# A change to a kernel

A Trainium2 kernel in raw Bass. Each change is traced through the code before it is run; then its result is given, and at the end why.

## The inputs

From the reference program:

~~~python
kernel_name = 'mk_gnn_preln_d4_gnn_r16_56ef97'
~~~

The reference program's inputs, by name, type and shape:

~~~text
x: float32 [3125, 128]
src: int32 [100000]
dst: int32 [100000]
edge_weight: float32 [100000]
L0_gnn_W_msg: float32 [2, 256, 256]
L0_gnn_b_msg: float32 [2, 256]
L0_gnn_W_ih: float32 [2, 384, 256]
L0_gnn_W_hh: float32 [2, 384, 128]
L0_gnn_b_ih: float32 [2, 384]
L0_gnn_b_hh: float32 [2, 384]
L1_gnn_W: float32 [128, 128]
L1_gnn_b: float32 [128]
L2_gnn_W_src: float32 [128, 128]
L2_gnn_b_src: float32 [128]
L2_gnn_W_dst: float32 [128, 128]
L2_gnn_b_dst: float32 [128]
L2_gnn_W_v: float32 [128, 128]
L2_gnn_b_v: float32 [128]
L3_gnn_W1: float32 [128, 128]
L3_gnn_b1: float32 [128]
L3_gnn_W_self: float32 [128, 128]
L3_gnn_W_neigh: float32 [128, 128]
L3_gnn_b_sage: float32 [128]
L3_gnn_W2: float32 [128, 128]
L3_gnn_b2: float32 [128]
~~~

## The kernel

This version passes the check below. Parts that the changes do not touch are left out, as marked.

~~~python
import concourse.bass as bass
from concourse import mybir
from contextlib import ExitStack
N = 3125
E = 100000
P = 128
F = 128
NBR = -(-N // P)
NB = 28
NG = NB // 4
TAIL = N - (NBR - 1) * P
TILE = 128
CT = 4
CE = CT * TILE
# ... lines 15 to 17 left out
EB = 7
TR = EB * P
FULL = E // TILE
REST = E - FULL * TILE
# ... lines 22 to 24 left out
WIN = 256
NT = -(-E // TILE)
NW = NT // 2
NCH = 7
CW = 512
MC = NCH * CW
X0 = N
PADC = MC - 1
ORDER = [6, 0, 1, 2, 3, 4, 5]
FIRST = [0, 1, 2, 3, 4, 5, 6]
AEV = [2, 1, 3, 4, 5, 6, 7]
GRP = [(b, min(4, NBR - b)) for b in range(0, NBR, 4)]
NQ = NCH * len(GRP)
NTL = NCH * NBR
# ... lines 39 to 49 stand in the diff
    ctx = ExitStack()
    with ctx:
        def sb(name, shape, dt=f32):
            return ctx.enter_context(nc.sbuf_tensor(name, shape, dt))
        def sem(name):
            return ctx.enter_context(nc.semaphore(name))
        def dram(name, shape, dt=f32):
            return nc.dram_tensor(name, shape, dt).ap()
        cut_d = dram("cut_d", (TR * TILE,), bf16)
        wsum_d = dram("wsum_d", (TR * TILE, 1))
        adj_d = dram("adj_d", (ADJ + NT * TILE, 2))
        cnt_d = dram("cnt_d", (NCH, P, NBR, CW), bf16)
        row_d = dram("row_d", (3, 2, TR * TILE), bf16)
        tab_sv = dram("tab_sv", (NBR * P, 2 * F))
        tab_d = dram("tab_d", (NBR * P, F))
        seg_d = dram("seg_d", (TR * TILE,), bf16)
        run_d = dram("run_d", (NC * CE + NB * P, F))
        run_z = run_d.rearrange("(p k e) f -> p k (e f)", p=P, e=7)
        frac_d = dram("frac_d", (NC * CE, 2 * F))
        X = sb("X", [P, NBR, F])
# ... lines 70 to 72 left out
        V = sb("V", [P, NB, F])
        HTx = sb("HTx", [P, NB * P + 1])
        HT = HTx[:, 0:NB * P]
# ... lines 76 to 86 left out
        bq = sb("bq", [96, 3 * P])
        bq3 = sb("bq3", [96, 3 * P], bf16)
        ident = sb("ident", [P, P])
        ones = sb("ones", [P, P])
        dst_i, src_i, w_t, dst_f = (VT[:, k * TR:(k + 1) * TR].rearrange("p (b e) -> p b e", e=TILE) for k in range(4))
        dst_i, src_i = dst_i.bitcast(i32), src_i.bitcast(i32)
        src_e = sb("src_e", [P, TR])
        head_e = sb("head_e", [P, TR])
        prev_i = sb("prev_i", [P, EB], i32)
        prev_f = sb("prev_f", [P, EB])
        zero = sb("zero", [P, TILE], bf16)
        masks = sb("masks", [P, 3, EB, TILE], bf16)
        keep_t, cut_t, seg_t = (masks[:, k, :, :] for k in range(3))
        onesb = sb("onesb", [P, TILE], bf16)
        identb = sb("identb", [P, P], bf16)
        nident = sb("nident", [P, P])
        tfirst_i = sb("tfirst_i", [P, EB], i32)
# ... lines 104 to 120 left out
        tails = HTx[0:1, 0:2 * TR].rearrange("p (u t) -> p u t", u=2)
        carry = HTx[0:1, 2 * TR:3 * TR + 1]
        cprev = sb("cprev", [P, EB])
# ... lines 124 to 131 left out
        G = sb("G", [P, R, CT, 2 * F])
        mring = sb("mring", [P, R, CE], bf16)
        ST = sb("ST", [P, 2, CE])
        OSF = sb("OSF", [P, 2, CT, 2 * F])
        OS = OSF[:, :, :, 0:F]
        RB = sb("RB", [P, 2 * CE + 1])
# ... lines 138 to 140 left out
        DN = HT[:, 0:2 * CE].rearrange("p (s e) -> p s e", s=2)
        sring = HT[:, 2 * CE:4 * CE].bitcast(bf16).rearrange("p (s e) -> p s e", s=R)
        M2 = sb("M2", [P, 2, 2, 512])
        Ee, NV = M2[:, 0, :, :], M2[:, 1, :, :]
        big = G[:, :, :, :].rearrange("p a b c -> p (a b c)")
# ... lines 146 to 151 left out
        EV = big[:, 0:2 * 4 * 256].rearrange("p (s k c) -> p s k c", s=2, c=256)
        TF = M2[:, :, :, :].rearrange("p a b c -> p (a b c)")[:, 0:EB * F].rearrange("p (b f) -> p b f", f=F)
        vf = V[:, :, :].rearrange("p b c -> p (b c)")
        P_t = V[:, 0:EB, :]
        lead = V[:, EB:2 * EB, :]
        head_t = V[:, 2 * EB:3 * EB, :]
        S_t = V[:, 3 * EB:4 * EB, :]
        m2 = M2[:, :, :, :].rearrange("p a b c -> p (a b c)")
        src_f, first_t = (m2[:, k * TR:(k + 1) * TR].rearrange("p (b e) -> p b e", e=TILE) for k in range(2))
        src_n = src_e[:, :].bitcast(i32)
# ... lines 162 to 168 stand in the diff
        adj = big[:, 0:4 * 2 * CW].rearrange("p (s c u) -> p s c u", s=4, u=2)
        resid = big[:, 0:NBR * F].rearrange("p (b f) -> p b f", f=F)
        onehot = m2.bitcast(bf16).rearrange("p (s k c) -> p s k c", s=2, c=CW)
        degb = big[:, 0:NBR * P]
        dst_t, prev_t, col_t, tmp_t, sel = vf[:, 0:784], vf[:, 784:784 + 785], vf[:, 1570:1570 + 784], vf[:, 2356:2356 + 784], vf[:, 3140:3140 + P]
        pay = D01[:, :, :].rearrange("p a b -> p (a b)")[:, 0:4 * NW].rearrange("p (w k u) -> p w k u", k=2, u=2)
        mk = masks[:, :, :, :].rearrange("p a b c -> p (a b c)")
        xsp = mk[:, 0:3 * CW].rearrange("p (m k f) -> p m k f", m=3, f=F)
        xdr = mk[:, 3 * CW:4 * CW].rearrange("p (k f) -> p k f", f=F)
        xcol_i = ST[:, :, :].rearrange("p a b -> p (a b)")[:, 0:784].bitcast(i32)
        rb = RB[:, :]
        xcols, xdeg = rb[:, 0:CW], rb[:, CW:2 * CW]
        osf = OSF[:, :, :, :].rearrange("p a b c -> p (a b c)").bitcast(bf16)
        ring = [osf[:, 0:2048], osf[:, 2048:4096], ST[:, :, :].rearrange("p a b -> p (a b)").bitcast(bf16),
                mring[:, :, :].rearrange("p a b -> p (a b)")]
        PS = ctx.enter_context(nc.psum_tensor("PS", [P, 8, 512], f32))
# ... lines 185 to 201 left out
        rowt = sem("rowt")
        rowsd = sem("rowsd")
        rowst = sem("rowst")
        rld = [sem(f"rld{k}") for k in range(4)]
        eqd = sem("eqd")
        prod = sem("prod")
        wrl = sem("wrl")
        summed = sem("summed")
# ... lines 210 to 231 left out
        nstep = sem("nstep")
        tr = sem("tr")
# ... lines 234 to 275 left out
        runz = sem("runz")
        bqz = sem("bqz")
        bqld = sem("bqld")
        bqd = sem("bqd")
        hdld = sem("hdld")
        prep2 = sem("prep2")
        keyed = sem("keyed")
# ... lines 283 to 305 left out
        def _(sp):
            sp.wait_ge(cleared, 4)
            for tile, name in ((src_i, "src"), (dst_i, "dst"), (w_t, "edge_weight")):
                nfull = FULL // P
                sp.dma_start(tile[:, 0:nfull, :], a[name][0:nfull * P * TILE].rearrange("(b p e) -> p b e", p=P, e=TILE)).then_inc(eld, 16)
                sp.dma_start(tile[0:FULL - nfull * P, nfull, :], a[name][nfull * P * TILE:FULL * TILE].rearrange("(p e) -> p e", e=TILE)).then_inc(eld, 16)
                sp.dma_start(tile[FULL - nfull * P:FULL - nfull * P + 1, nfull, 0:REST], a[name][FULL * TILE:E].rearrange("(o e) -> o e", o=1)).then_inc(eld, 16)
            whole = E // TR
            sp.dma_start(w_row[0:whole, :], a["edge_weight"][0:whole * TR].rearrange("(p e) -> p e", e=TR)).then_inc(wrl, 16)
            sp.dma_start(w_row[whole:whole + 1, 0:E - whole * TR], a["edge_weight"][whole * TR:E].rearrange("(o e) -> o e", o=1)).then_inc(wrl, 16)
            def fill(j):
                sp.dma_start(adj_d[j * SZ:(j + 1) * SZ, :].rearrange("(p k c) u -> p k (c u)", p=P, c=CW),
                             rb[:, 0:2 * CW].unsqueeze(1).to_broadcast([P, NBR, 2 * CW])).then_inc(fsem[j], 16)
            sp.wait_ge(zeroed, 1)
            fill(ORDER[0])
            for k, j in enumerate(ORDER):
                if k + 1 < NCH:
                    fill(ORDER[k + 1])
                if k + 2 == NCH:
                    ends = a["dst"][0:(NW - 1) * WIN].rearrange("(w e) -> w e", e=WIN)
                    for i, (p0, w0, n) in enumerate(((1, 0, 127), (0, 127, 128), (0, 255, 128), (0, 383, NW - 1 - 383))):
                        sp.dma_start(hd_i[p0:p0 + n, i:i + 1], ends[w0:w0 + n, WIN - 1:WIN], allow_slow_non_contiguous=True).then_inc(hdld, 16)
                    ends = a["dst"][0:FULL * TILE].rearrange("(t e) -> t e", e=TILE)
                    sp.dma_start(prev_i[1:P, 0:1], ends[0:P - 1, TILE - 1:TILE], allow_slow_non_contiguous=True).then_inc(prevld, 16)
                    sp.dma_start(prev_i[:, 1:EB - 1], ends[P - 1:(EB - 1) * P - 1, TILE - 1:TILE].rearrange("(b p) o -> p (b o)", p=P), allow_slow_non_contiguous=True).then_inc(prevld, 16)
# ... lines 331 to 344 stand in the diff
            def cnt_load(q):
                j, (b0, nb) = ORDER[q // len(GRP)], GRP[q % len(GRP)]
                sp.dma_start(ring[q % 4][:, 0:nb * CW].rearrange("p (b c) -> p b c", c=CW), cnt_d[j, :, b0:b0 + nb, :]).then_inc(cld[q % 4], 16)
            def cnt_store(q):
                j, (b0, nb) = FIRST[q // len(GRP)], GRP[q % len(GRP)]
                sp.wait_ge(cvt, (q // len(GRP)) * NBR + b0 + nb)
                sp.dma_start(cnt_d[j, :, b0:b0 + nb, :], ring[q % 4][:, 0:nb * CW].rearrange("p (b c) -> p b c", c=CW)).then_inc(cnst[q % 4], 16)
            def unzip_pass():
                sp.wait_ge(summed, NP)
# ... lines 354 to 379 left out
            def att_pass():
                sp.wait_ge(segst, 16)
                def load(h, c):
                    at = bass.ds(c * CE, CE)
                    sp.dma_start(GZ[:, h, :, :], run_d[at, :].rearrange("(k e) f -> e k f", e=TILE)).then_inc(gld[h], 16)
                    sp.dma_start(mring[:, h, :], cut_d[at].partition_broadcast(P)).then_inc(gld[h], 16)
                    sp.dma_start(sring[:, h, :], seg_d[at].partition_broadcast(P)).then_inc(gld[h], 16)
                def store(q, c):
                    sp.wait_ge(ev, c + 1)
                    sp.dma_start(frac_d[bass.ds(c * CE, CE), :].rearrange("(k e) f -> e k f", e=TILE), OSF[:, q, :, :]).then_inc(odma[q], 16)
# ... lines 390 to 414 left out
            sp.wait_ge(tfg, 16 * EB)
            at_tiles = run_d[0:NC * CE, :].rearrange("(t e) f -> t (e f)", e=TILE)[:, 0:F]
# ... lines 417 to 425 left out
            sp.dma_start(out[0:(NBR - 1) * P, :].rearrange("(j p) f -> p j f", p=P), X[:, 0:NBR - 1, :]).then_inc(zsem, 16)
            sp.dma_start(out[(NBR - 1) * P:N, :], X[0:TAIL, NBR - 1, :]).then_inc(zsem, 16)
            sp.wait_ge(zsem, 32)
        @block.gpsimd
        def _(pool):
            pool.memset(ident[:, :], 0.0).then_inc(cst, 1)
# ... lines 432 to 448 left out
            pool.affine_select(out=ident[:, :], in_=ident[:, :], compare_op=ALU.not_equal, fill=1.0, base=0,
# ... lines 450 to 452 left out
            def scatter():
                def issue(k, g, w):
                    pool.indirect_dma_start(adj_d, bass.IndirectOffsetOnAxis(ap=place[:, 2 * w + k:2 * w + k + 1], axis=0), pay[:, w, k, :], None).then_inc(sgr[k][g % 2], 16)
                def landed(k, g):
                    pool.wait_ge(sgr[k][g % 2], 16 * GW * (g // 2 + 1))
                pool.wait_ge(gated, 1)
                for g in range(NSG + 1):
                    if g < NSG:
# ... lines 461 to 468 stand in the diff
                        for w in range((g - 1) * GW, g * GW):
                            issue(1, g - 1, w)
                    if g >= 2:
                        landed(1, g - 2)
                        pool.sem_inc(gdn, 1)
                landed(1, NSG - 1)
                pool.sem_inc(gdn, 1)
            def last_sums():
# ... lines 477 to 480 left out
            def att_pass():
# ... lines 482 to 486 left out
                for b in range(EB):
# ... lines 488 to 501 left out
            pool.wait_ge(runz, 64)
# ... lines 503 to 508 left out
        def _(pe):
            def turn4(bank, blocks):
                for k, b in enumerate(blocks):
                    last = nc.tensor.transpose(PS[:, bank, k * P:(k + 1) * P], b, ident[:, :])
# ... lines 513 to 524 left out
            pe.wait_ge(eld, 16 * 9)
            for n, (tab, ready, b0) in enumerate(((src_f, srcd, 0), (w_t, srcd, 2), (dst_f, dstd, 4))):
                pe.wait_ge(ready, 1)
                for b in range(EB):
                    last = nc.tensor.transpose(PS[:, b0 + b // 4, (b % 4) * P:(b % 4 + 1) * P], tab[:, b, :], ident[:, :])
                last.then_inc(pst, 1)
            pe.wait_ge(cst2, 4)
            pe.wait_ge(prep2, 1)
            nc.tensor.matmul(PS[:, 6, 0:512], sel, dst_t[:, 0:512], start=True, stop=True)
# ... lines 534 to 553 stand in the diff
                if n >= 2:
                    pe.wait_ge(tre, n - 1)
                turn4(4 + n % 2, [WN[:, b, :] for b in range(4 * g, min(4 * g + 4, NWB))]).then_inc(tr, 1)
                state["tr"] += 1
            pe.wait_ge(tre, state["tr"])
            for t in range(2):
                ih = WT[:, t * 13 + 4:t * 13 + 10, :].rearrange("p (q m) c -> p q m c", m=2)
                if t:
                    pe.wait_ge(cg, t)
                for half in range(2):
                    for m in range(2):
                        last = nc.tensor.matmul(PS[:, 6 + half, 0:384], WN[:, t * 13 + 2 * m + half, :], ih[:, :, m, :], start=m == 0, stop=m == 1)
                for m in range(2):
# ... lines 567 to 572 stand in the diff
                    last = nc.tensor.matmul(PS[0:1, 6 - 2 * u + b // 4, (b % 4) * P:(b % 4 + 1) * P], t[:, b, P - 1:P], ident[:, :], start=True, stop=True)
            last.then_inc(pst, 1)
            pe.wait_ge(carryd, 1)
            for b in range(EB):
                last = nc.tensor.matmul(PS[:, 6, b:b + 1], carry[0:1, b * P:(b + 1) * P], ones[0:1, 0:1], start=True, stop=True)
            last.then_inc(pst, 1)
            pe.wait_ge(segm, 1)
            for b in range(EB):
# ... lines 581 to 589 stand in the diff
                pe.wait_ge(tre, state["tr"])
                for ci in range(NCH):
                    s = ci % 2
                    if ci >= 2:
                        pe.wait_ge(aev0, ci - 1)
                    for b in range(NBR):
                        q = ci * len(GRP) + b // 4
                        pe.wait_ge(cvt, ci * NBR + b + 1)
                        rhs = ring[q % 4][:, (b % 4) * CW:(b % 4 + 1) * CW]
                        for k, h in enumerate((split1, split2, split3)):
                            nc.tensor.matmul(PS[:, s, :], h[:, b, :], rhs, start=b == 0 and k == 0, stop=b == NBR - 1 and k == 2, skip_group_check=True)
                        last = nc.tensor.matmul(PS[:, 2 + s, :], onesb[:, :], rhs, start=b == 0, stop=b == NBR - 1, skip_group_check=True)
# ... lines 602 to 627 left out
            def dense_pass(d, tile, after):
                f = {"n": 0}
                def fold(bank, w):
# ... lines 631 to 634 left out
                    for k in range(4):
                        for m in range(3):
                            last = nc.tensor.matmul(PS[:, bank, 0:w], xsp[:, m, k, :], onehot[:, s, k, 0:w], start=False, stop=k == 3 and m == 2, skip_group_check=True)
                    last.then_inc(acc, 1)
                for ci, j in enumerate(ORDER):
                    bank = 6 if ci == 0 else 4 + ci % 2
                    if ci >= 3:
                        pe.wait_ge(aev, NCH * (d - 1) + AEV[ci - 2])
                    for b in range(NBR):
                        tile(ci, b, PS[:, bank, :])
# ... lines 645 to 647 left out
                    else:
                        fold(bank, CW)
# ... lines 650 to 654 left out
            def counts(d, take):
                def tile(ci, b, o):
# ... lines 657 to 659 left out
                    rhs = ring[q % 4][:, (b % 4) * CW:(b % 4 + 1) * CW]
                    for k, h in enumerate((split1, split2, split3)):
# ... lines 662 to 670 left out
            def att_pass():
                pe.wait_ge(cst2, 2)
                def front(i, h, c, young):
# ... lines 674 to 678 left out
                    for k in range(CT):
                        o = PS[:, q, k * P:(k + 1) * P]
                        nc.tensor.matmul(o, G[:, h, k, 0:F], ident[:, :], is_transpose=True, start=k == 0, stop=False, skip_group_check=True)
                        last = nc.tensor.matmul(o, GZ[:, h, k, :], HM[:, q, k * P:(k + 1) * P], start=False, stop=False, skip_group_check=True)
                    last.then_inc(ga, 1)
                def lift(q, c):
                    pe.wait_ge(ge, c + 1)
                    nc.tensor.matmul(PS[:, q, :], ident[:, :], Ee[:, q, :], start=False, stop=True, skip_group_check=True).then_inc(leaky, 1)
# ... lines 687 to 697 left out
                def body(i, first, final):
                    for h in range(R):
# ... lines 700 to 707 left out
                        nc.tensor.matmul(PS[:, 4 + q, :], ident[:, :], RB[:, q * CE:(q + 1) * CE], start=True, stop=False)
# ... lines 709 to 726 left out
            for r in range(2):
# ... lines 728 to 732 left out
                def gates(g):
# ... lines 734 to 738 left out
                    for k in range(KB(g)):
                        n = slice(g * 512 + k * P, g * 512 + (k + 1) * P)
                        nc.tensor.matmul(PS[:, k, :], bmul[:, n], bgate[:, r, :], start=True, stop=False)
                        nc.tensor.matmul(PS[:, k, 0:256], HT[:, n], hh[:, 0:2, :], start=False, stop=False)
                        nc.tensor.matmul(PS[:, k, 384:512], HT[:, n], hh[:, 2, :], start=False, stop=False)
# ... lines 744 to 768 left out
            def xw(g):
                for k in range(KB(g)):
                    last = nc.tensor.matmul(PS[:, 6 + g % 2, k * P:(k + 1) * P], HT[:, g * 512 + k * P:g * 512 + (k + 1) * P], WD[:, 0, :], start=True, stop=True)
# ... lines 772 to 780 left out
            pe.wait_ge(bqd, 1)
            def qkv(g):
                for k in range(KB(g)):
                    o = PS[:, 4 * (g % 2) + k, 0:384]
                    nc.tensor.matmul(o, HT[:, g * 512 + k * P:g * 512 + (k + 1) * P], WT[:, 26:29, :], start=True, stop=False)
                    last = nc.tensor.matmul(o, onesb[0:96, :], bq3[:, :], start=False, stop=True)
# ... lines 787 to 793 left out
            product(lambda g: nc.tensor.matmul(PS[:, 6 + g % 2, 0:KB(g) * P], WD[:, 1, :], HT[:, g * 512:g * 512 + KB(g) * P], start=True, stop=True))
# ... lines 795 to 798 left out
            def scale(g):
# ... lines 800 to 802 left out
                for k in range(KB(g)):
                    b = 4 * g + k
                    last = nc.tensor.matmul(PS[:, n % 2, k * P:(k + 1) * P], invdeg[:, b:b + 1].to_broadcast([P, P]), ident[:, :], start=True, stop=True)
# ... lines 806 to 809 left out
            def hidden(g):
                n = slice(g * 512, g * 512 + KB(g) * P)
# ... lines 812 to 815 left out
            def last_product(g):
                for k in range(KB(g)):
                    nc.tensor.matmul(PS[:, 6 + g % 2, k * P:(k + 1) * P], HT[:, g * 512 + k * P:g * 512 + (k + 1) * P], WD[:, 4, :], start=True, stop=False)
# ... lines 819 to 822 left out
        def _(act):
# ... lines 824 to 836 left out
            def take_agg(d, cols, raw, after):
                raw()
                nc.scalar.activation(xcols[:, 0:NW], PS[:, 6, X0 - 6 * CW:X0 - 6 * CW + NW], ACT.Copy).then_inc(xev, 1)
                for n, ci in enumerate([1, 0, 2, 3, 4, 5, 6]):
                    j, bank = ORDER[ci], 6 if ci == 0 else 4 + ci % 2
                    act.wait_ge(acc, NCH * (d - 1) + n + 1)
                    nc.scalar.activation(cols[:, j * CW:j * CW + KB(j) * P], PS[:, bank, 0:KB(j) * P], ACT.Copy).then_inc(aev, 1)
# ... lines 844 to 888 left out
            for k, n in enumerate(("src", "v", "dst")):
                act.dma_start(WN[:, 26 + k, :], a[f"L2_gnn_W_{n}"]).then_inc(ldw, 16)
            for k, n in enumerate(("L1_gnn_W", "L3_gnn_W1", "L3_gnn_W_self", "L3_gnn_W_neigh", "L3_gnn_W2")):
# ... lines 892 to 898 left out
            for k, n in enumerate(("src", "v", "dst")):
                for m in range(3):
                    act.dma_start(bq[32 * m:32 * m + 1, k * P:(k + 1) * P], a[f"L2_gnn_b_{n}"].rearrange("(o f) -> o f", o=1)).then_inc(bqld, 16)
            act.wait_ge(cleared, 8)
            for t in range(2):
                act.dma_start(bgate[1:2, t, 0:384], a["L0_gnn_b_ih"][t:t + 1, :]).then_inc(ldb, 16)
                act.dma_start(bgate[2:3, t, 0:256], a["L0_gnn_b_hh"][t:t + 1, 0:256]).then_inc(ldb, 16)
                act.dma_start(bgate[2:3, t, 384:512], a["L0_gnn_b_hh"][t:t + 1, 256:384]).then_inc(ldb, 16)
            act.dma_start(X[:, 0:NBR - 1, :], a["x"][0:(NBR - 1) * P, :].rearrange("(j p) f -> p j f", p=P)).then_inc(xld, 16)
# ... lines 908 to 926 stand in the diff
                act.wait_ge(pwt, t + 1)
# ... lines 928 to 935 stand in the diff
                    s = ci % 2
                    act.wait_ge(gdone, (ci + 1) * len(GRP))
                    if ci == NCH - 1:
                        nc.scalar.activation(xcols[:, 0:NW], PS[:, s, X0 - 6 * CW:X0 - 6 * CW + NW], ACT.Copy)
                        nc.scalar.activation(xdeg[:, 0:NW], PS[:, 2 + s, X0 - 6 * CW:X0 - 6 * CW + NW], ACT.Copy).then_inc(xev, 1)
                    n = slice(j * CW, j * CW + KB(j) * P)
                    nc.scalar.activation(AT[:, n], PS[:, s, 0:KB(j) * P], ACT.Copy)
                    real = min(KB(j) * P, N - j * CW)
                    nc.scalar.activation(VT[:, j * CW:j * CW + real], PS[:, 2 + s, 0:real], ACT.Copy).then_inc(aev0, 1)
                for j in range(NCH):
                    act.wait_ge(fadd, j + 1)
                    n = slice(j * CW, j * CW + KB(j) * P)
                    nc.scalar.activation(bmul[0:1, n], degb[0:1, n], ACT.Copy).then_inc(dgr, 1)
            for r in range(2):
                if r:
                    take(groups(HT))
                def gates(g):
# ... lines 953 to 956 left out
                    n = slice(0, KB(g))
# ... lines 958 to 970 left out
            take(groups(HT))
# ... lines 972 to 981 left out
            take(groups(HT))
            for g in range(NG):
# ... lines 984 to 987 left out
                b0 = 4 * (g % 2)
                nc.scalar.activation(EV[:, g % 2, 0:n, :], PS[:, b0:b0 + n, 0:256], ACT.Copy)
                nc.scalar.activation(V[:, 4 * g:4 * g + n, :], PS[:, b0:b0 + n, 256:384], ACT.Copy).then_inc(mev, 1)
# ... lines 991 to 993 left out
            take(groups(HT))
# ... lines 995 to 1000 left out
            for g in range(NG):
                act.wait_ge(mm, state["mm"] + 1)
                nc.scalar.activation(groups(HT)[g], PS[:, 6 + g % 2, 0:KB(g) * P], ACT.Relu, bias=bcol[:, 1:2]).then_inc(mev, 1)
# ... lines 1004 to 1009 left out
        def _(dve):
            chain = {"n": 0}
            def step(ins):
                chain["n"] += 1
                ins.then_inc(nstep, 1)
                dve.wait_ge(nstep, chain["n"])
# ... lines 1016 to 1024 left out
            v.memset(X[:, NBR - 1:NBR, :], 0.0).then_inc(cleared, 4)
            v.memset(bq[:, :], 0.0).then_inc(bqz, 1)
            v.memset(bmul[:, :], 1.0)
            v.memset(onesb[:, :], 1.0)
# ... lines 1029 to 1041 left out
            pv = PS[:, :, :].rearrange("p b c -> p (b c)")
            v.tensor_copy(dst_t, pv[:, 2048:2048 + 784]).then_inc(prep2, 1)
            step(v.tensor_copy(src_e[:, :], pv[:, 0:TR]))
            step(v.tensor_tensor(col_t, col_t, dst_t, ALU.subtract))
            def parts(k, x):
                step(v.tensor_copy(pieces[:, 0, k, :], x))
                step(v.tensor_tensor(rest, x, pieces[:, 0, k, :], ALU.subtract))
                step(v.tensor_copy(pieces[:, 1, k, :], rest))
                return v.tensor_tensor(pieces[:, 2, k, :], rest, pieces[:, 1, k, :], ALU.subtract)
            dve.wait_ge(pst, 4)
            step(v.tensor_copy(prev_t[:, 1:785], pv[:, 3072:3072 + 784]))
            pairs = lambda t: t.rearrange("p (w k) -> p w k", k=2)
            step(v.tensor_tensor(pairs(tmp_t), pairs(dst_t), pairs(prev_t[:, 0:784])[:, :, 0:1].to_broadcast([P, 392, 2]), ALU.is_equal))
            step(v.tensor_tensor(col_t, col_t, tmp_t, ALU.mult))
            step(v.tensor_tensor(col_t, col_t, dst_t, ALU.add))
            step(v.tensor_scalar(col_t, col_t, float(PADC), None, ALU.min))
            step(v.tensor_copy(tmp_t.bitcast(i32), col_t))
            step(v.tensor_scalar(tmp_t.bitcast(i32), tmp_t.bitcast(i32), 9, None, ALU.logical_shift_right))
            step(v.tensor_copy(tmp_t, tmp_t.bitcast(i32)))
            step(v.scalar_tensor_tensor(col_t, tmp_t, float((NBR * P - 1) * CW), col_t, ALU.mult, ALU.add))
            v.memset(off_f[:, NT:TR], 0.0)
            step(v.scalar_tensor_tensor(off_f[:, 0:NT], src_e[:, 0:NT], float(CW), col_t[:, 0:NT], ALU.mult, ALU.add))
            dve.sem_inc(prep2, 1)
            step(v.tensor_copy(place[:, :], off_f[:, 0:NT]))
# ... lines 1066 to 1072 stand in the diff
            step(v.tensor_scalar(gate_i[:, 0:NSG], gate_i[:, 0:NSG], 9, None, ALU.logical_shift_right))
            step(v.tensor_copy(gate_f[:, 0:NSG], gate_i[:, 0:NSG]))
            step(v.tensor_scalar(gate_f[:, 0:NSG], gate_f[:, 0:NSG], 2.0, float(NCH), ALU.add, ALU.min))
            step(v.tensor_copy(gate_i[:, 0:NSG], gate_f[:, 0:NSG]))
            for j in range(6):
# ... lines 1078 to 1083 stand in the diff
                x, c, h = X[:, 0:NBR, :], A[:, 0:NBR, :], H[:, 0:NBR, :]
                step(v.tensor_reduce(mean[:, 0:NBR], x, AX.X, ALU.add))
                step(v.tensor_scalar(mean[:, 0:NBR], mean[:, 0:NBR], 1.0 / F, None, ALU.mult))
                step(v.tensor_tensor(c, x, bc(mean), ALU.subtract))
                step(v.tensor_tensor(h, c, c, ALU.mult))
                step(v.tensor_reduce(tmpn[:, 0:NBR], h, AX.X, ALU.add))
                v.tensor_scalar(tmpn[:, 0:NBR], tmpn[:, 0:NBR], 1.0 / F, EPS, ALU.mult, ALU.add).then_inc(lnv, 1)
# ... lines 1091 to 1128 stand in the diff
            step(v.tensor_tensor(keep_t[:, :, 0], dst_f[:, :, 0], prev_f[:, :], ALU.is_equal))
            v.tensor_scalar(cut_t, keep_t, BIG, -BIG, ALU.mult, ALU.add).then_inc(cutd, 1)
            for b in range(EB):
                v.tensor_tensor_scan(P_t[:, b, :], keep_t[:, b, :], w_t[:, b, :], 0.0, ALU.mult, ALU.add)
                last = v.tensor_tensor_scan(lead[:, b, :], keep_t[:, b, :], zero[:, :], 1.0, ALU.mult, ALU.add)
            last.then_inc(tailsd, 1)
            step(v.tensor_scalar(prev_f[:, :], dst_f[:, :, 0], float(NBR * P - 1), None, ALU.min))
            step(v.tensor_copy(tfirst_i[:, :], prev_f[:, :]))
            step(v.tensor_scalar(src_f, keep_t, -1.0, 1.0, ALU.mult, ALU.add))
            step(v.memset(src_f[:, :, 0], 0.0))
            for b in range(EB):
                step(v.tensor_tensor_scan(first_t[:, b, :], onesb[:, :], src_f[:, b, :], 0.0, ALU.mult, ALU.add))
            step(v.tensor_copy(seg_t, first_t))
            step(v.memset(src_f[:, :, 0], 1.0))
            step(v.scalar_tensor_tensor(head_t, first_t, 1.0, src_f, ALU.add, ALU.mult))
            v.tensor_scalar(head_t, head_t, -1.0, None, ALU.add).then_inc(segm, 1)
            dve.wait_ge(pst, 5)
            v.memset(carry[:, 0:1], 0.0)
            v.tensor_copy(tails[:, 0, :], pv[0:1, 3072:3072 + TR])
            step(v.tensor_copy(tails[:, 1, :], pv[0:1, 2048:2048 + TR]))
            v.tensor_tensor_scan(carry[:, 1:TR + 1], tails[:, 1, :], tails[:, 0, :], 0.0, ALU.mult, ALU.add).then_inc(carryd, 1)
            dve.wait_ge(pst, 6)
            step(v.tensor_copy(cprev[:, :], PS[:, 6, 0:EB]))
            for b in range(EB):
                last = v.scalar_tensor_tensor(S_t[:, b, :], lead[:, b, :], cprev[:, b:b + 1], P_t[:, b, :], ALU.mult, ALU.add)
            last.then_inc(wsumd, 1)
            dve.wait_ge(hdld, 64)
            step(v.tensor_copy(hd[:, :], hd_i[:, :]))
            for j in range(NCH):
                v.tensor_scalar(hdj[:, j, :], hd[:, :], float(-j * CW), None, ALU.add)
# ... lines 1159 to 1172 stand in the diff
            v.memset(VT[:, N:NBR * P], 0.0)
            def gathered():
                for g in range(NG):
                    dve.wait_ge(agg[g], 16 * KB(g))
            def split(h, scratch):
                step(v.tensor_copy(split1, h))
                step(v.tensor_tensor(scratch, h, split1, ALU.subtract))
                step(v.tensor_copy(split2, scratch))
                step(v.tensor_tensor(split3[:, :, :], scratch, split2, ALU.subtract))
                dve.sem_inc(hsr, 1)
            def hots(s, j):
                for k in range(4):
                    last = v.tensor_scalar(onehot[:, s, k, :], iota_c[:, :], hdj[:, j, k:k + 1], None, ALU.is_equal)
                last.then_inc(ohd, 1)
            def split_extras(d, bank):
                dve.wait_ge(xtr, d + 1)
                x = [xsp[:, m, :, :].rearrange("p k f -> p (k f)") for m in range(3)]
                step(v.tensor_copy(x[0], PS[:, bank, :]))
                step(v.tensor_tensor(xcols, PS[:, bank, :], x[0], ALU.subtract))
                step(v.tensor_copy(x[1], xcols))
                v.tensor_tensor(x[2], xcols, x[1], ALU.subtract).then_inc(xrd, 1)
            def first_pass():
# ... lines 1195 to 1199 left out
                for n in range(NCH + 1):
# ... lines 1201 to 1204 left out
                    if n >= 1:
                        j, s = n - 1, (n - 1) % 2
                        c = slice(j * CW, j * CW + KB(j) * P)
                        dve.wait_ge(fold0, j + 1)
                        dve.wait_ge(aev0, j + 1)
                        v.tensor_tensor(AT[:, c], AT[:, c], PS[:, 4 + s, 0:KB(j) * P], ALU.add)
                        step(v.tensor_tensor(degb[:, c], VT[:, c], PS[:, 6 + s, 0:KB(j) * P], ALU.add))
                        v.tensor_tensor(VT[:, c], degb[:, c], HT[:, c], ALU.mult).then_inc(fadd, 1)
# ... lines 1213 to 1215 left out
                dve.sem_inc(degd, 1)
            def places():
                dve.wait_ge(pfx, 1)
                r_ = slice(0, NBR)
                step(v.tensor_copy(cum[:, r_], PS[:, 7, 32:32 + NBR]))
                step(v.tensor_tensor_scan(offs[:, r_], ones[:, r_], cum[:, r_], 0.0, ALU.mult, ALU.add))
                step(v.tensor_tensor(offs[:, r_], offs[:, r_], cum[:, r_], ALU.subtract))
                step(v.tensor_tensor(cum[:, r_], offs[:, r_], PS[:, 7, 0:NBR], ALU.add))
                step(v.tensor_tensor(trow[:, r_], cum[:, r_], deg[:, r_], ALU.add))
                step(v.tensor_scalar(trow[:, r_], trow[:, r_], -1.0, 0.0, ALU.add, ALU.max))
                v.tensor_copy(last_i[:, r_], trow[:, r_]).then_inc(lasts, 1)
                dve.wait_ge(lasts, 1)
                step(v.tensor_scalar(trow[:, r_], nval[:, r_], float(NC * CE), None, ALU.add))
                step(v.tensor_tensor(cum[:, r_], cum[:, r_], trow[:, r_], ALU.subtract))
                step(v.tensor_tensor(cum[:, r_], cum[:, r_], has[:, r_], ALU.mult))
                step(v.tensor_tensor(cum[:, r_], cum[:, r_], trow[:, r_], ALU.add))
# ... lines 1232 to 1234 left out
                step(v.tensor_tensor(invdeg[:, :], invdeg[:, :], has[:, :], ALU.mult))
            def dense_pass(d, after):
# ... lines 1237 to 1242 left out
                for ci, j in enumerate(ORDER):
# ... lines 1244 to 1252 left out
            def unzip(ci):
                for b in range(NBR):
# ... lines 1255 to 1260 left out
                    v.tensor_copy(ring[q % 4][:, (b % 4) * CW:(b % 4 + 1) * CW], pairs[:, :, 3]).then_inc(cvt, 1)
            def att_pass():
# ... lines 1263 to 1265 left out
                dve.sem_inc(gstaged, 1)
# ... lines 1267 to 1270 left out
                def heads(i, h, c):
                    dve.wait_ge(gld[h], 48 * i + 48)
                    v.tensor_tensor(HM[:, h % 2, :].rearrange("p (k e) -> p k e", e=TILE),
                                    sring[:, h, :].rearrange("p (k e) -> p k e", e=TILE),
                                    head_e[:, bass.ds(c * CT, CT)].unsqueeze(2).to_broadcast([P, CT, TILE]),
                                    ALU.is_equal).then_inc(hm, 1)
                def weighted(h, c):
# ... lines 1278 to 1280 left out
                    v.tensor_tensor(NV[:, q, :], D01[:, q, CE:2 * CE], PS[:, 6 + q, :], ALU.mult).then_inc(gback, 1)
                def denominator(h, c, young, chunk0):
# ... lines 1283 to 1287 left out
                    v.tensor_tensor_scan(DN[:, q, :], PS[:, 4 + q, :], D01[:, q, CE:2 * CE], DN[:, 1 - q, CE - 1:CE], ALU.mult, ALU.add).then_inc(gback, 1)
                def numerator(h, c):
                    q = h % 2
                    dve.wait_ge(gback, GB * c + 1)
                    v.tensor_tensor_scan(ST[:, q, :], PS[:, 4 + q, :], NV[:, q, :], ST[:, 1 - q, CE - 1:CE], ALU.mult, ALU.add).then_inc(gback, 1)
                def body(i, first, final):
                    for h in range(R):
# ... lines 1295 to 1303 left out
                        v.tensor_tensor_scan(RB[:, e0 + 1:e0 + CE + 1], mring[:, h, :], PS[:, q, :], RB[:, e0:e0 + 1], ALU.add, ALU.max).then_inc(gfront, 1)
# ... lines 1305 to 1316 left out
                    body(i, False, False)
                body(IT - 1, False, True)
                weighted((NC - 1) % R, NC - 1)
                denominator((NC - 1) % R, NC - 1, False, False)
                numerator((NC - 1) % R, NC - 1)
            st = {"gr": 0, "inv": 0}
            dve.wait_ge(h_ready, 1)
            dve.wait_ge(maskst, 16)
# ... lines 1325 to 1331 stand in the diff
                    split(H[:, 0:NBR, :], V[:, 0:NBR, :])
                    dve.wait_ge(tre, TRE_R1)
                    v.tensor_tensor(VT[:, 0:NBR * P], degb, HT[:, 0:NBR * P], ALU.mult).then_inc(vtd, 1)
                def gates(g):
                    n = st["gr"]
                    kk = slice(4 * g, 4 * g + KB(g))
                    dve.wait_ge(gact, 2 * n + 1)
                    cd = cand.rearrange("p (k c) -> p k c", c=P)[:, 0:KB(g), :]
                    tn = tnh.rearrange("p (k c) -> p k c", c=P)[:, 0:KB(g), :]
                    oz = omz.rearrange("p (k c) -> p k c", c=P)[:, 0:KB(g), :]
                    step(v.tensor_tensor(cd, rgate.rearrange("p (k c) -> p k c", c=P)[:, 0:KB(g), :], PS[:, 0:KB(g), 384:512], ALU.mult))
                    v.tensor_tensor(cd, cd, PS[:, 0:KB(g), 256:384], ALU.add).then_inc(gdve, 1)
                    dve.wait_ge(gact, 2 * n + 2)
                    step(v.tensor_tensor(tn, tn, H[:, kk, :], ALU.subtract))
                    step(v.tensor_tensor(tn, tn, oz, ALU.mult))
                    step(v.tensor_tensor(tn, tn, has[:, kk].unsqueeze(2).to_broadcast([P, KB(g), F]), ALU.mult))
                    v.tensor_tensor(H[:, kk, :], H[:, kk, :], tn, ALU.add).then_inc(gdve, 1)
                    st["gr"] += 1
                if r == 0:
# ... lines 1351 to 1354 left out
                    dve.sem_inc(h_ready, 1)
# ... lines 1356 to 1360 left out
            step(v.tensor_tensor(wlast[:, :], wlast[:, :], has[:, :], ALU.mult))
            step(v.tensor_scalar(wlast[:, :], wlast[:, :], 1.0, None, ALU.add))
# ... lines 1363 to 1366 left out
            step(v.tensor_tensor(dis[:, :], dis[:, :], wlast[:, :], ALU.mult))
            step(v.tensor_tensor(X[:, 0:NBR, :], X[:, 0:NBR, :], H[:, 0:NBR, :], ALU.add))
# ... lines 1369 to 1372 left out
            r_ = slice(0, NBR)
            step(v.tensor_tensor(A[:, r_, :], A[:, r_, :], V[:, r_, :], ALU.add))
            step(v.tensor_tensor(A[:, r_, :], A[:, r_, :], bc(dis), ALU.mult))
            step(v.tensor_tensor(A[:, r_, :], A[:, r_, :], b1bc[:, :].unsqueeze(1).to_broadcast([P, NBR, F]), ALU.add))
            step(v.tensor_tensor(X[:, r_, :], X[:, r_, :], A[:, r_, :], ALU.add))
# ... lines 1378 to 1382 left out
            step(v.tensor_tensor(A[:, r_, :], A[:, r_, :], H[:, r_, :], ALU.mult))
            step(v.tensor_tensor(A[:, r_, :], A[:, r_, :], bc(has), ALU.mult))
            step(v.tensor_tensor(X[:, r_, :], X[:, r_, :], A[:, r_, :], ALU.add))
# ... lines 1386 to 1389 left out
            def scale(g):
# ... lines 1391 to 1393 left out
                c = slice(g * 512, g * 512 + KB(g) * P)
                v.tensor_tensor(AT[:, c], AT[:, c], PS[:, n % 2, 0:KB(g) * P], ALU.mult).then_inc(scl, 1)
# ... lines 1396 to 1398 left out
            v.tensor_tensor(X[:, r_, :], X[:, r_, :], H[:, r_, :], ALU.add).then_inc(osem, 1)
# ... lines 1400 to 1424 left out
~~~

## The check

Each version is built for the chip and then run in the instruction-level simulator with its race detector on. The run must end, and the outputs must be finite and agree with the reference within bounds. A version can fail by a data race, a semaphore race, a deadlock, NaN or inf, wrong values, a read of memory that it has not written, or a refusal by the build. The simulator fills memory that was never written with NaN and refuses most reads of bytes that still belong to an earlier tile.

## Change 1, to the kernel above

~~~diff
--- before.py
+++ after.py
@@ -39,11 +39,8 @@
 ADJ = NBR * P * MC
 GW = 17
 NSG = NW // GW
-NP = -(-NW // 2)
-PA = 128
+NP = -(-NW // 4)
 PC = 512
-KBANK = [0, 1, 4, 5]
-WBANK = [2, 3, 6, 7]
 def build(nc, a, out):
     f32, bf16, i32 = mybir.dt.float32, mybir.dt.bfloat16, mybir.dt.int32
     ALU, ACT, AX = mybir.AluOpType, mybir.ActivationFunctionType, mybir.AxisListType
@@ -162,7 +159,7 @@
         halves = AH[:, :, :].bitcast(bf16)
         split1, split2 = halves[:, :, 0:F], halves[:, :, F:2 * F]
         off_f = big[:, 0:TR]
-        sums = [big[:, TR:TR + 4 * PC], M2[:, :, :, :].rearrange("p a b c -> p (a b c)"), HT[:, 0:4 * PC]]
+        sums = [big[:, TR:TR + 6 * PC], vf[:, 0:6 * PC], HT[:, 0:6 * PC]]
         pieces = HT[:, 0:3 * TR].bitcast(bf16).rearrange("p (m k c) -> p m k c", m=3, k=2)
         rest = HT[:, 3 * TR:4 * TR]
         w_row = mring[:, :, :].rearrange("p a b -> p (a b)").bitcast(f32)[:, 0:TR]
@@ -331,14 +328,14 @@
                     sp.dma_start(prev_i[0:FULL - (EB - 1) * P + 1, EB - 1:EB], ends[(EB - 1) * P - 1:FULL, TILE - 1:TILE], allow_slow_non_contiguous=True).then_inc(prevld, 16)
                 sp.wait_ge(fsem[j], 16)
                 sp.sem_inc(filled, 1)
+            for k in range(4):
+                sp.dma_start(run_z[:, k * 29:(k + 1) * 29, :], rb[:, 0:896].unsqueeze(1).to_broadcast([P, 29, 896])).then_inc(runz, 16)
             sp.wait_ge(cutd, 1)
             sp.dma_start(cut_d.rearrange("(b p e) -> p b e", p=P, e=TILE), cut_t).then_inc(maskst, 16)
             sp.wait_ge(segm, 1)
             sp.dma_start(seg_d.rearrange("(b p e) -> p b e", p=P, e=TILE), seg_t).then_inc(segst, 16)
             sp.wait_ge(wsumd, 1)
             sp.dma_start(wsum_d.rearrange("(b p e) o -> p b (e o)", p=P, e=TILE), S_t).then_inc(wsumst, 16)
-            for k in range(4):
-                sp.dma_start(run_z[:, k * 29:(k + 1) * 29, :], rb[:, 0:896].unsqueeze(1).to_broadcast([P, 29, 896])).then_inc(runz, 16)
             def adj_load(order, n):
                 j, b = order[n // NBR], n % NBR
                 sp.dma_start(adj[:, n % 4, :, :], adj_v[j, b * P:(b + 1) * P, :, :]).then_inc(tld[n % 4], 16)
@@ -461,8 +458,8 @@
                         pool.wait_ge(filled, pool.value_load(gate_i[0:1, g:g + 1], min_val=1, max_val=NCH))
                         pool.sem_inc(opened, 1)
                         for w in range(g * GW, (g + 1) * GW):
-                            if w % 2 == 0 or w == g * GW:
-                                pool.wait_ge(summed, w // 2 + 1)
+                            if w % 4 == 0 or w == g * GW:
+                                pool.wait_ge(summed, w // 4 + 1)
                             issue(0, g, w)
                     if g >= 1:
                         landed(0, g - 1)
@@ -534,20 +531,18 @@
             nc.tensor.matmul(PS[:, 7, 0:272], sel, dst_t[:, 512:784], start=True, stop=True).then_inc(pst, 1)
             pe.wait_ge(prep2, 2)
             for b in range(EB):
-                last = nc.tensor.transpose(PS[:, 4 + b // 4, (b % 4) * P:(b % 4 + 1) * P], off_f[:, b:b + (P - 1) * EB + 1:EB], ident[:, :])
+                last = nc.tensor.transpose(PS[:, 2 + b // 4, (b % 4) * P:(b % 4 + 1) * P], off_f[:, b:b + (P - 1) * EB + 1:EB], ident[:, :])
             last.then_inc(rowt, 1)
-            def merge(start, stop):
-                for j in range(start, stop):
-                    g, s = j // 2, j % 2
-                    if s == 0:
-                        pe.wait_ge(rld[g % 4], 16 * (g // 4 + 1))
-                    if j >= 4:
-                        pe.wait_ge(prod, j - 3)
-                    for k, bank in enumerate((KBANK[j % 4], WBANK[j % 4])):
-                        last = nc.tensor.matmul(PS[:, bank, :], onesb[0:3, :], ring[g % 4][0:3, (2 * k + s) * PC:(2 * k + s + 1) * PC], start=True, stop=True)
+            def merge():
+                for j in range(NP):
+                    b0 = 4 * (j % 2)
+                    pe.wait_ge(rld[j % 4], 16 * (j // 4 + 1))
+                    if j >= 2:
+                        pe.wait_ge(prod, j - 1)
+                    for k in range(2):
+                        for s in range(2):
+                            last = nc.tensor.matmul(PS[:, b0 + 2 * k + s, :], onesb[0:3, :], ring[j % 4][0:3, (2 * k + s) * PC:(2 * k + s + 1) * PC], start=True, stop=True)
                     last.then_inc(keyed, 1)
-            merge(0, PA)
-            pe.wait_ge(prod, PA)
             pe.wait_ge(ldw, 16 * 20)
             for g in range(8):
                 n = state["tr"]
@@ -567,6 +562,9 @@
                     last = nc.tensor.matmul(PS[0:1, 4, 0:384], bmcol[:, t, m:m + 1], ih[:, :, m, :], start=m == 0, stop=m == 1)
                 last.then_inc(pwt, 1)
             pe.wait_ge(cg, 2)
+            pe.wait_ge(rowsd, 1)
+            merge()
+            pe.wait_ge(prod, NP)
             pe.wait_ge(tailsd, 1)
             for u, t in enumerate((P_t, lead)):
                 for b in range(EB):
@@ -581,9 +579,7 @@
                 last = nc.tensor.transpose(PS[:, 4 + b // 4, (b % 4) * P:(b % 4 + 1) * P], head_t[:, b, :], ident[:, :])
             last.then_inc(pst, 1)
             pe.wait_ge(h_ready, 1)
-            merge(PA, NP)
             pe.wait_ge(hsr, 1)
-            pe.wait_ge(prod, NP)
             turn_nodes(lambda b: H[:, b, :])
             def first_pass():
                 pe.wait_ge(summed, NP)
@@ -908,19 +904,14 @@
             act.dma_start(X[0:TAIL, NBR - 1, :], a["x"][(NBR - 1) * P:N, :]).then_inc(xld, 16)
             def row_load(g):
                 act.dma_start(ring[g % 4][0:3, :].rearrange("m (k c) -> m k c", k=2), row_d[:, :, g * 2 * PC:(g + 1) * 2 * PC]).then_inc(rld[g % 4], 16)
-            def merge(start, stop):
-                for g in range(start // 2, stop // 2):
-                    if g + 4 < -(-NP // 2):
-                        act.wait_ge(keyed, 2 * g + 2)
-                        row_load(g + 4)
+            def merge():
+                for g in range(NP - 4):
+                    act.wait_ge(keyed, g + 1)
+                    row_load(g + 4)
             act.wait_ge(rowsd, 1)
             for m in range(3):
                 for k in range(2):
                     act.dma_start(row_d[m, k, :].rearrange("(p c) -> p c", p=P), pieces[:, m, k, :]).then_inc(rowst, 16)
-            act.wait_ge(rowst, 96)
-            for g in range(4):
-                row_load(g)
-            merge(0, PA)
             take([wt[:, g * 512:min((g + 1) * 512, NWB * P)] for g in range(8)])
             act.wait_ge(ldb, 96)
             for t in range(2):
@@ -928,8 +919,11 @@
                 for half in range(2):
                     nc.scalar.activation(US[:, t, half, :], PS[:, 6 + half, 0:384], ACT.Copy)
                 nc.scalar.activation(bgate[0:1, t, 0:384], PS[0:1, 4, 0:384], ACT.Copy).then_inc(cg, 1)
+            act.wait_ge(rowst, 96)
+            for g in range(4):
+                row_load(g)
+            merge()
             ln_sqrt(1)
-            merge(PA, NP)
             take(groups(HT))
             def first_pass():
                 for ci, j in enumerate(FIRST):
@@ -1066,7 +1060,7 @@
             dve.wait_ge(wrl, 32)
             step(parts(1, w_row))
             dve.wait_ge(rowt, 1)
-            parts(0, pv[:, 2048:2048 + TR]).then_inc(rowsd, 1)
+            parts(0, pv[:, 1024:1024 + TR]).then_inc(rowsd, 1)
             firsts = dst_t[0:1, 0:2 * GW * NSG].rearrange("p (g t) -> p g t", t=2 * GW)[:, :, 0]
             lasts_t = prev_t[0:1, 1:1 + 2 * GW * NSG].rearrange("p (g t) -> p g t", t=2 * GW)[:, :, 2 * GW - 1]
             step(v.tensor_copy(gate_i[:, 0:NSG], lasts_t))
@@ -1078,6 +1072,14 @@
                 step(v.tensor_scalar(gate_f[:, 0:NSG], firsts, float((j + 1) * CW), 0.0, ALU.is_lt, ALU.add, accum_out=gate_f[:, NSG + j:NSG + j + 1]))
             step(v.tensor_scalar(gate_f[:, NSG:NSG + 6], gate_f[:, NSG:NSG + 6], 1.0, None, ALU.max))
             v.tensor_copy(gate_i[:, NSG:NSG + 6], gate_f[:, NSG:NSG + 6]).then_inc(gated, 1)
+            dve.wait_ge(bqld, 16 * 9)
+            step(v.tensor_copy(bq3[:, :], bq[:, :]))
+            for m in range(2):
+                for p in range(32 * (m + 1), 96, 32):
+                    r = slice(p, p + 32)
+                    step(v.tensor_tensor(bq[r, :], bq[r, :], bq3[r, :], ALU.subtract))
+                    step(v.tensor_copy(bq3[r, :], bq[r, :]))
+            dve.sem_inc(bqd, 1)
             def bc(t):
                 return t[:, 0:NBR].unsqueeze(2).to_broadcast([P, NBR, F])
             def layernorm(n):
@@ -1091,38 +1093,42 @@
                 dve.wait_ge(lns, n)
                 step(v.reciprocal(rstd[:, 0:NBR], rstd[:, 0:NBR]))
                 v.scalar_tensor_tensor(h, c, 0.0, bc(rstd), ALU.max, ALU.mult).then_inc(h_ready, 1)
-            def merge(start, stop):
+            def merge():
                 def shaped(j):
-                    n = min(2 * j + 2, NW) - 2 * j
-                    T = sums[j % 3].rearrange("p (u x) -> p u x", u=2)[:, :, 0:n * PC]
-                    return n, T, T.rearrange("p u (w k e) -> p u w k e", w=n, k=2)
-                def rows(bank, n):
-                    return PS[:, bank, 0:n * WIN].rearrange("p (w e) -> p w e", w=n).unsqueeze(2).to_broadcast([P, n, 2, WIN])
+                    n = min(4 * j + 4, NW) - 4 * j
+                    T = sums[j % 3].rearrange("p (u x) -> p u x", u=2)
+                    return n, T[:, :, 0:n * TILE].rearrange("p u (w e) -> p u w e", e=TILE), T[:, :, n * TILE:3 * n * TILE].rearrange("p u (w e) -> p u w e", e=WIN)
+                def rows(j, k, n):
+                    return PS[:, 4 * (j % 2) + 2 * k:4 * (j % 2) + 2 * k + 2, :].rearrange("p b c -> p (b c)")[:, 0:n * WIN].rearrange("p (w e) -> p w e", e=WIN)
                 def equal(j):
-                    n, _, T = shaped(j)
-                    keys = off_f[:, 4 * j:4 * j + 2 * n].rearrange("p (w k) -> p w k", k=2).unsqueeze(3).to_broadcast([P, n, 2, WIN])
+                    n, T0, T1 = shaped(j)
+                    keys = off_f[:, 8 * j:8 * j + 2 * n].rearrange("p (w k) -> p w k", k=2).unsqueeze(3)
                     dve.wait_ge(keyed, j + 1)
                     if j >= 3:
                         dve.wait_ge(summed, j - 2)
-                    v.tensor_tensor(T[:, 1, :, :, :], rows(KBANK[j % 4], n), keys, ALU.is_equal).then_inc(eqd, 1)
+                    v.tensor_tensor(T0[:, 1, :, :], rows(j, 0, n)[:, :, 0:TILE], keys[:, :, 0, :].to_broadcast([P, n, TILE]), ALU.is_equal)
+                    v.tensor_tensor(T1[:, 1, :, :], rows(j, 0, n), keys[:, :, 1, :].to_broadcast([P, n, WIN]), ALU.is_equal).then_inc(eqd, 1)
                 def product(j):
-                    n, _, T = shaped(j)
+                    n, T0, T1 = shaped(j)
                     dve.wait_ge(eqd, j + 1)
-                    v.tensor_tensor(T[:, 0, :, :, :], T[:, 1, :, :, :], rows(WBANK[j % 4], n), ALU.mult).then_inc(prod, 1)
+                    v.tensor_tensor(T0[:, 0, :, :], T0[:, 1, :, :], rows(j, 1, n)[:, :, 0:TILE], ALU.mult)
+                    v.tensor_tensor(T1[:, 0, :, :], T1[:, 1, :, :], rows(j, 1, n), ALU.mult).then_inc(prod, 1)
                 def total(j):
-                    n, T, _ = shaped(j)
+                    n, T0, T1 = shaped(j)
                     dve.wait_ge(prod, j + 1)
-                    v.tensor_reduce(pay[:, 2 * j:2 * j + n, :, :].rearrange("p w k u -> p u (w k)"), T.rearrange("p u (x e) -> p u x e", e=WIN), AX.X, ALU.add).then_inc(summed, 1)
-                equal(start)
-                equal(start + 1)
-                for j in range(start, stop):
-                    if j > start:
+                    s = pay[:, 4 * j:4 * j + n, :, :].rearrange("p w k u -> p k u w")
+                    v.tensor_reduce(s[:, 0, :, :], T0, AX.X, ALU.add)
+                    v.tensor_reduce(s[:, 1, :, :], T1, AX.X, ALU.add).then_inc(summed, 1)
+                equal(0)
+                equal(1)
+                for j in range(NP):
+                    if j >= 1:
                         total(j - 1)
                     product(j)
-                    if j + 2 < stop:
+                    if j + 2 < NP:
                         equal(j + 2)
-                total(stop - 1)
-            merge(0, PA)
+                total(NP - 1)
+            merge()
             dve.wait_ge(prevld, 48)
             step(v.tensor_copy(prev_f[:, :], prev_i[:, :]))
             v.tensor_tensor(keep_t[:, :, 1:TILE], dst_f[:, :, 1:TILE], dst_f[:, :, 0:TILE - 1], ALU.is_equal)
@@ -1159,14 +1165,6 @@
             step(v.tensor_copy(identb[:, :], ident[:, :]))
             dve.wait_ge(pst, 7)
             step(v.tensor_copy(head_e[:, :], pv[:, 2048:2048 + TR]))
-            dve.wait_ge(bqld, 16 * 9)
-            step(v.tensor_copy(bq3[:, :], bq[:, :]))
-            for m in range(2):
-                for p in range(32 * (m + 1), 96, 32):
-                    r = slice(p, p + 32)
-                    step(v.tensor_tensor(bq[r, :], bq[r, :], bq3[r, :], ALU.subtract))
-                    step(v.tensor_copy(bq3[r, :], bq[r, :]))
-            dve.sem_inc(bqd, 1)
             dve.wait_ge(xld, 32)
             dve.wait_ge(pwt, 2)
             layernorm(1)
@@ -1325,7 +1323,6 @@
             dve.wait_ge(segst, 16)
             dve.wait_ge(wsumst, 16)
             split(H[:, 0:NBR, :], V[:, 0:NBR, :])
-            merge(PA, NP)
             for r in range(2):
                 if r:
                     dve.wait_ge(h_ready, 2)
~~~

### Trace

1. Hunks in order.
 - Constants: NP = ceil(391/4) = 98. PA, KBANK and WBANK go.
 - `sums`: 6*PC = 3072 columns each, in `big`, `vf` (was M2) and `HT`.
 - SP: the four `run_z` stores move ahead of the `cutd` wait.
 - Pool: `summed` is awaited per four windows.
 - PE: the key rows go to banks 2/3. One `merge()` with bank sets 0-3 and 4-7 follows the weight work.
 - ACT: row loads (one slot per j) and `merge()` move after the `cg` block.
 - DVE: `parts(0)` reads from column 1024, the `bq3` block moves up, merge has split tile and window views, and the late merge is gone.

2. Sizes. NW = 391, NSG = 23, TR = 896. `sring` turns 1024 fp32 columns into R*CE bf16, so R = 4 and `big` has 4096 columns. `big[:, 896:3968]` fits and misses `off_f` (0:896). `vf` has 28*128 = 3584 columns, and 3072 fits. `HT` has 3584. `pay` uses 1564 of D01, whose per-q rows reach 2*CE = 1024, so 2048 exist.

3. Does `vf[:, 0:3072]` destroy something still needed? It covers `dst_t`, `prev_t`, `col_t` and most of `tmp_t`; `sel` starts at 3140. PE's reads of `dst_t` end at `pst` 4, which DVE awaits. `firsts` and `lasts_t` are read by stepped DVE instructions before `merge()`. `P_t` and `lead` are written by DVE after the last `total`. The old contents are dead by the first write, in equal(1).

4. Does `HT[:, 0:3072]` overwrite `pieces` during their DMA? Its first write is equal(2), behind `keyed` 3. PE reaches that only through `rld`, and ACT issues `row_load` only after `act.wait_ge(rowst, 96)`. The six stores have landed by then.

5. Banks 2/3 for the key rows. They held the transposed `w_t`. PE overwrites them after `prep2` 2, a sequencer increment behind a stepped DVE instruction, so earlier DVE reads have completed. Lines 1029-1041 are left out; any DVE reader there precedes this. `pv[:, 1024:1920]` lies in banks 2 and 3, matching `2 + b // 4`.
 Next PE starts the weight transposes in 4/5 while DVE may still be in `parts(0)`. Those are different banks, and `dst_t` and `prev_t` were copied out of 4-7 before `prep2` 2.

6. PE merge entry. `cg` 2 frees 4, 6 and 7 from ACT. The `tre` wait frees 4/5 from the transposes. `pe.wait_ge(rowsd, 1)` frees 2/3. The Trainium skill makes any two engines on one bank and quadrant an error. j=0 writes 0-3 and j=1 writes 4-7. j=2 waits `prod` 1, the end of product(0), which is behind equal(0) on the strictly FIFO vector queue. At j=50 the wait is `prod` 49, product(48), same bank set. At j=97 it is `prod` 96, product(95). Afterwards `prod` 98 precedes the `tails` matmuls in 4-7.

7. Row ring. Loads 0-3 go first, then g=0..93 load 4..97, each after `keyed` g+1. That is PE finishing slot g%4. The wait is `16 * (j // 4 + 1)`: j=0 gives 16, j=4 gives 32, j=97 gives 400. Slot 1 receives 25 loads (1,5,...,97), so 400 matches. Each `rld` semaphore has one DMA in flight. The last load ends at 98*1024 = 100352, under 114688. Slot 3 shares bytes with `w_row`, whose last read precedes `rowsd`.

8. Is there a wait cycle? ACT: `rowsd`, stores, weight evacuation, `cg`, loads, then `keyed` up to 94, then `ln_sqrt`. PE: rowt, weights, `cg` 2, merge. DVE: equal(0), equal(1), product(0), equal(2), total(0), product(1), equal(3). Equal(2) needs `keyed` 3, which needs `prod` 1, already issued. Equal(j+2) needs `summed` j, and total(j-1) precedes it. `ln_sqrt` serves a layernorm after DVE's merge. The moved `bqld` wait depends on ACT DMAs issued before its `rowsd` wait. No cycle appears.

9. Shapes. For n=4, T is u by 1536, T0 is 0:512 as 4x128 and T1 is 512:1536 as 4x256. At j=97, n = 391-388 = 3: T0 is 0:384, T1 is 384:1152 as 3x256. `rows` takes 768 of 1024 columns over two banks; the Trainium skill's advanced page allows one instruction to read several PSUM banks. Keys [P,n,1] broadcast over 128 or 256. The `pay` view [P,u,w] matches the reduce of [P,u,w,e]. Each vector instruction has at most one PSUM tensor.

10. Same-engine reads. `equal` and `product` put the increment on the second of two instructions. Product(j) waits `eqd` j+1 and total(j) waits `prod` j+1; completion of the second in a FIFO queue covers the first. `total` does likewise for `summed`, which Pool reads. Equal(j) waits `summed` j-2, so the slot of total(j-3) is free.

11. Meaning. Tile 0 of each window now sums only over its own 128 edges; tile 1 sums over 256. Does a key in both tiles end wrong? Both payloads hit the same `adj_d` row. Pool does `landed(0, g - 1)` before `issue(1, g - 1, w)`, so tile 1's full sum is written last. A key only in tile 0 is complete at 128. Duplicates inside one scatter carry equal values, so whichever lands is right. Group g's phase 0 overlaps group g-1's phase 1, but a dst continued from the previous window goes to its own extra column, so keys differ. The order is what makes this right, and it is present.

12. w=0 waits 1; w=17 waits 5; w=388 waits 388//4+1 = 98. Window w lives in j = w//4, so each is exact. Lines 477-480 of `last_sums` are left out.

13. `run_z` earlier. It reads `rb[:, 0:896]`, zeros already used by the fills; RB is rewritten by ACT's `xcols` much later, behind `gdone`. 4*29*7*128 = 103936 rows are cleared as before, and `pool.wait_ge(runz, 64)` remains. Issuing it earlier only lengthens its lead.

14. `bq3` earlier touches only `bq` and `bq3`, after `bqld` 144, with starts 32 and 64 on both inputs. PE still waits `bqd` 1.

15. Weighing. The riskiest new access is the scatter of tile 0's partial sum, closed by `landed(0, g - 1)` before phase 1; next is bank reuse across the new order, closed by `rowsd`, `cg` 2 and `prod`. Residual doubt lies in left-out aliases of `big` and `V`. The forecast is a pass.

Verdict before the run: it passes the check (chance of passing: 85 in 100).

### Result

The version passed the check. It also gave the right result on a Trainium2 chip.

## Why change 1 passed

A near version failed with a data race:

~~~text
PsumBankConflict: PSUM bank conflict (core 0): DVE READ(PS) and the earlier PE WRITE(PS) both use PSUM bank 4, partitions 0-31, and nothing orders them: the earlier instruction is PE instruction #34 and engine DVE is only synchronized with PE instructions through #30.
Prior Instruction I-7200 :  PE Matmult out=[dt.float32@PS_set+2432:[[4096, 128], [1, 128]]] in=[dt.float32@ident_set:[[128, 128], [1, 128]], dt.float32@AH_set+384:[[6400, 128], [1, 128]]] start_tensor_calc=True stop_tensor_calc=True is_transpose=True tile_size=(128, 128) tile_position=(0, 0)  update:S[tr]++1
[cut]
~~~

From that version to this one:

~~~diff
--- before.py
+++ after.py
@@ -532,5 +532,5 @@
             pe.wait_ge(prep2, 2)
             for b in range(EB):
-                last = nc.tensor.transpose(PS[:, 4 + b // 4, (b % 4) * P:(b % 4 + 1) * P], off_f[:, b:b + (P - 1) * EB + 1:EB], ident[:, :])
+                last = nc.tensor.transpose(PS[:, 2 + b // 4, (b % 4) * P:(b % 4 + 1) * P], off_f[:, b:b + (P - 1) * EB + 1:EB], ident[:, :])
             last.then_inc(rowt, 1)
             def merge():
@@ -563,4 +563,5 @@
                 last.then_inc(pwt, 1)
             pe.wait_ge(cg, 2)
+            pe.wait_ge(rowsd, 1)
             merge()
             pe.wait_ge(prod, NP)
@@ -1060,5 +1061,5 @@
             step(parts(1, w_row))
             dve.wait_ge(rowt, 1)
-            parts(0, pv[:, 2048:2048 + TR]).then_inc(rowsd, 1)
+            parts(0, pv[:, 1024:1024 + TR]).then_inc(rowsd, 1)
             firsts = dst_t[0:1, 0:2 * GW * NSG].rearrange("p (g t) -> p g t", t=2 * GW)[:, :, 0]
             lasts_t = prev_t[0:1, 1:1 + 2 * GW * NSG].rearrange("p (g t) -> p g t", t=2 * GW)[:, :, 2 * GW - 1]
~~~

The change removes the PE `merge(0, PA)` and `pe.wait_ge(prod, PA)` that stood between the key-row transposes and the weight work. In the passing kernel that merge waited on `rld`, and ACT issued those loads only after `rowsd`, so DVE had finished `parts(0, ...)` before PE reused bank 4.

Now PE goes from `last.then_inc(rowt, 1)` to `turn4(4 + n % 2, ...)` with no wait on DVE. The near version kept the key rows in banks 4/5. Its message names PE #34 writing PS+2432, which is bank 4, column 384, with `tr`++. That is the fourth block of the first weight `turn4`. DVE was synchronized only through PE #30, likely by `rowt`. The DVE read is likely `parts(0, pv[:, 2048:2048 + TR])`.

This version writes `PS[:, 2 + b // 4, ...]` and reads `pv[:, 1024:1024 + TR]`: all of bank 2 and 384 columns of bank 3. The printed weight work uses banks 4 to 7, so nothing touches 2/3 until `merge()`, which follows `pe.wait_ge(rowsd, 1)`. The `rld` waits likely order that reuse too (removing either was not run).

The message and the Trainium skill's PSUM page give the rule: two engines may not use one bank and quadrant unordered.

The trace in hindsight. The forecast was right. Step 5 decided it: it set the weight transposes in 4/5 beside a still running `parts(0)` and found different banks. Step 6 closed the later reuse of 2/3 with `rowsd`. The recounted values hold: slot 1's 25 loads and 400, the 98*1024 = 100352 columns, the 103936 rows, the Pool waits 1, 5 and 98. Step 5 rested on left-out lines for earlier readers of banks 2/3, and step 15 for aliases of `big` and `V`; the simulator result settles these doubts for the checker, and the correct chip run shows only that the result came out right there.

To carry over. When a block between two PE phases is moved away, list the waits it carried and check whether the next PE writes enter a PSUM bank that DVE may still be reading.
